# A change to a kernel

A Trainium2 kernel in raw Bass. Each change is traced through the code before it is run; then its result is given, and at the end why.

## The inputs

From the reference program:

~~~python
kernel_name = 'mk_adaln_d2_jaxref_r8_d8c63c'
~~~

The reference program's inputs, by name, type and shape:

~~~text
L0_attn_x: float32 [16, 256, 128]
L0_attn_Wattn: float32 [128, 384]
L0_attn_battn: float32 [384]
L0_attn_Wproj: float32 [128, 128]
L0_attn_bproj: float32 [128]
L0_attn_embk: float32 [128, 8]
L0_attn_embv: float32 [128, 8]
L0_ffn_gate_w: float32 [128, 8]
L0_ffn_c_fc: float32 [8, 128, 512]
L0_ffn_fc_bias: float32 [8, 1, 512]
L0_ffn_c_proj: float32 [8, 512, 128]
L0_ffn_proj_bias: float32 [8, 1, 128]
L0_c: float32 [16, 128]
L0_wmod: float32 [128, 768]
L1_attn_wq: float32 [128, 128]
L1_attn_bq: float32 [128]
L1_attn_wk: float32 [128, 128]
L1_attn_bk: float32 [128]
L1_attn_wv: float32 [128, 128]
L1_attn_bv: float32 [128]
L1_attn_wo: float32 [128, 128]
L1_attn_bo: float32 [128]
L1_attn_wi1: float32 [64, 128]
L1_attn_bi1: float32 [64]
L1_attn_wi2: float32 [1, 64]
L1_attn_bi2: float32 [1]
L1_ffn_Wr: float32 [128, 8]
L1_ffn_br: float32 [8]
L1_ffn_Wi: float32 [8, 128, 512]
L1_ffn_bi: float32 [8, 512]
L1_ffn_Wg: float32 [8, 128, 512]
L1_ffn_bg: float32 [8, 512]
L1_ffn_Wo: float32 [8, 512, 128]
L1_ffn_bo: float32 [8, 128]
L1_ffn_gamma: float32 [8, 128]
L1_ffn_beta: float32 [8, 128]
L1_c: float32 [16, 128]
L1_wmod: float32 [128, 768]
~~~

## The kernel

This version passes the check below. Parts that the changes do not touch are left out, as marked.

~~~python
from contextlib import ExitStack
import concourse.bass as bass
from concourse import mybir
ALU = mybir.AluOpType
ACT = mybir.ActivationFunctionType
AX = mybir.AxisListType
F32 = mybir.dt.float32
I32 = mybir.dt.int32
U32 = mybir.dt.uint32
BF16 = mybir.dt.bfloat16
P = 128
B, T, C, H = 16, 256, 128, 16
# ... lines 13 to 26 left out
def view(ap, offset, dims):
    return bass.AP(ap.tensor, ap.offset + offset, [list(ap.ap[0])] + dims)
def wait(eng, sem, value):
    if isinstance(value, int) and value <= 0:
        return
    eng.wait_ge(sem, value)
def phase_semaphore(nc, k, name):
# ... lines 34 to 48 left out
def norm_phase(nc, k, name, layer, beside, r, counted):
    with ExitStack() as ctx:
        def sb(n, s, dt=F32):
            return ctx.enter_context(nc.sbuf_tensor(n + name, s, dt))
        def sem(n):
            return phase_semaphore(nc, k, n + name)
# ... lines 55 to 58 left out
        ps_out = ctx.enter_context(nc.psum_tensor("ps_out" + name, [P, 2, CH], F32))
        ps_rows = ctx.enter_context(nc.psum_tensor("ps_rows" + name, [P, 3, CH], F32))
# ... lines 61 to 149 left out
        def _(act):
# ... lines 151 to 154 left out
            def normalise(c):
                act.wait_ge(shift_ready, c // 2 + 1)
                wait(act, back, c - 2)
                for j in range(4):
                    t = 4 * c + j
                    m = act.activation(normed[:, c % 3, j * P:(j + 1) * P], k.x[:, t, :], ACT.Identity,
                                       scale=rstd[:, t:t + 1], bias=shift[:, t:t + 1])
                m.then_inc(norm_act, 1)
            def modulate(c):
                act.wait_ge(back, c + 1)
                for s in range(CH // T):
                    b = c * (CH // T) + s
                    m = act.activation(k.hT[:, b * T:(b + 1) * T], ps_out[:, c % 2, s * T:(s + 1) * T], ACT.Identity,
                                       scale=k.mod[:, layer, 3, b:b + 1], bias=k.mod[:, layer, 2, b:b + 1])
                m.then_inc(h_ready, 1)
            def copy_rows(c):
                act.wait_ge(rows_turned, 2 * c + 1)
                act.activation(r.rows[:, 4 * c:4 * c + 2, :], ps_rows[:, 2 * c % 3, 0:2 * (C + E)].rearrange("p (j c) -> p j c", j=2),
                               ACT.Copy).then_inc(r.rows_act, 1)
# ... lines 174 to 211 left out
def open_phase(nc, d, k, a):
    with ExitStack() as ctx:
        def sb(n, s, dt=F32):
            return ctx.enter_context(nc.sbuf_tensor(n, s, dt))
        def sem(n):
            return phase_semaphore(nc, k, n)
# ... lines 218 to 233 left out
        ps_g = ctx.enter_context(nc.psum_tensor("ps_g0", [P, 2, CH], F32))
        ps_h = ctx.enter_context(nc.psum_tensor("ps_h0", [P, 2, CH], F32))
        ps_q = ctx.enter_context(nc.psum_tensor("ps_q0", [P, CH], F32))
        ps_k = ctx.enter_context(nc.psum_tensor("ps_k0", [P, CH], F32))
        ps_v = ctx.enter_context(nc.psum_tensor("ps_v0", [P, CH], F32))
        ps_m = ctx.enter_context(nc.psum_tensor("ps_m0", [P, CH], F32))
# ... lines 240 to 428 left out
        def _(act):
            def modulate(n):
# ... lines 431 to 433 left out
                for s in range(CH // T):
                    b = n * (CH // T) + s
                    m = act.activation(k.hT[:, b * T:(b + 1) * T], ps_h[:, n % 2, s * T:(s + 1) * T], ACT.Identity,
                                       scale=k.mod[:, 0, 1, b:b + 1], bias=k.mod[:, 0, 0, b:b + 1])
# ... lines 438 to 442 left out
            def normalise(n):
                act.wait_ge(shift_ready, n + 1)
                wait(act, back, n - 1)
                for j in range(4):
                    t = 4 * n + j
                    m = act.activation(normed[:, n % 2, j * P:(j + 1) * P], x_rows[:, t, :], ACT.Identity,
                                       scale=rstd[:, t:t + 1], bias=shift[:, t:t + 1])
# ... lines 450 to 454 left out
            act.activation(cond_exp[:, :, :], cond[:, :, :], ACT.Exp, scale=-1.0).then_inc(exp_ready, 1)
# ... lines 456 to 465 left out
            act.activation(flip_v[:, :], ps_v[:, P:P + HD], ACT.Copy).then_inc(flip_copied, 1)
# ... lines 467 to 555 left out
def rel_attention_phase(nc, k, a):
    with ExitStack() as ctx:
        def sb(n, s, dt=F32):
            return ctx.enter_context(nc.sbuf_tensor(n, s, dt))
        def sem(n):
            return phase_semaphore(nc, k, n)
# ... lines 562 to 570 left out
        gates, wproj = sb("gates0", [P, 2, 2, C]), sb("wproj_b0", [P, 2, C])
        stats = sb("stats_x0", [P, 2, 6])
        warm = sb("warm1", [P, 1])
        ps_s = ctx.enter_context(nc.psum_tensor("ps_s", [P, GROUPS, CH], F32))
        ps_t = ctx.enter_context(nc.psum_tensor("ps_t", [P, 2, CH], F32))
        ps_r = ctx.enter_context(nc.psum_tensor("ps_r", [P, CH], F32))
        ps_y = ctx.enter_context(nc.psum_tensor("ps_y", [P, 2, T], F32))
# ... lines 578 to 580 left out
        inv_copied, y_ready, projd, added = (sem(n) for n in ("inv_copied", "y_ready", "projd", "added"))
# ... lines 582 to 618 left out
        def _(sp):
            def gate_rows(b):
                wait(sp, wproj_ready, b - 1)
                wait(sp, x_biased, b - 1)
                sp.dma_start(gates[:, b % 2, :, :], bass.AP(k.gate_dram.tensor, 6 * C * b, [[0, P], [1, 2 * C]])).then_inc(gates_in[b % 2], 16)
# ... lines 624 to 634 left out
        def _(pool):
# ... lines 636 to 648 left out
            def gate_weights(b):
                pool.wait_ge(gates_in[b % 2], 16 * (b // 2 + 1))
                wait(pool, projd, b - 1)
                pool.tensor_tensor(wproj[:, b % 2, :], a.wproj[:, :], gates[:, b % 2, 0, :], ALU.mult).then_inc(wproj_ready, 1)
                xs = k.x[:, 2 * b:2 * b + 2, :]
                pool.tensor_tensor(xs, xs, view(gates[:, b % 2, 1, :], 0, [[0, 2], [1, C]]), ALU.add).then_inc(x_biased, 1)
# ... lines 655 to 681 left out
        def _(pe):
# ... lines 683 to 709 left out
            def turn(m, part):
# ... lines 711 to 713 left out
                for u in range(part * half, min(n, half + part * half)):
# ... lines 715 to 734 left out
            def values(b, half):
                pe.wait_ge(copied, copies(NP * b + 2 * half + 2))
                pe.wait_ge(v_ready, b + 1)
                if half == 0:
                    wait(pe, added, b)
# ... lines 740 to 809 left out
        def _(dve):
# ... lines 811 to 831 left out
            def add(b):
                dve.wait_ge(projd, b + 1)
                dve.wait_ge(x_biased, b + 1)
                xs = k.x[:, 2 * b:2 * b + 2, :]
                dve.tensor_tensor(xs, ps_y[:, 0, :].rearrange("p (u c) -> p u c", u=2), xs, ALU.add).then_inc(added, 1)
            def statistics(b):
                dve.wait_ge(added, b + 1)
# ... lines 839 to 849 left out
                    shift(m)
                if m == 0:
                    dve.memset(probT[P // 2:P, 0, :, 0:2, :], 0.0)
                    dve.memset(probT[P // 2:P, 2, :, 0:2, :], 0.0).then_inc(low_clear, 1)
                if j == 0 and b >= 2:
                    normalize(b - 2)
                if exists(m - 1):
                    row_sums(m - 1)
                if j == 0 and 1 <= b <= B:
                    invert(b - 1)
                if j == 0 and b >= 2:
                    add(b - 2)
                if j == 1 and b >= 2:
                    statistics(b - 2)
            statistics(B - 1)
        @block.scalar
        def _(act):
            def exp(m):
                act.wait_ge(subbed, m + 1)
                p_ = split(prob[:, m % 2, 0, :], m)
                act.activation(p_, p_, ACT.Exp).then_inc(expd, 1)
            def copy(m):
                j, t = m % NP, turns(m)
                for unit in units(m):
                    act.wait_ge(turned, t + 1)
                    for row, to, n, ch, s in unit:
                        act.activation(probT[to:to + n, store(m, ch), :, (2 * j + s) % 4, :],
                                       ps_t[row:row + n, t % 2, :].rearrange("p (g c) -> p g c", g=GROUPS),
                                       ACT.Copy).then_inc(copied, 1)
                    t += 1
            def copy_rel(m):
                act.wait_ge(rel_done, m + 1)
                wait(act, rel_masked, m - 2)
                act.activation(rel_raw[:, m % 3, :], ps_r[:, 0:T], ACT.Copy).then_inc(rel_copied, 1)
            act.activation(warm[:, :], k.eps[:, 0:1], ACT.Exp)
            for m in range(STEPS):
                b, j = place(m)
                if m == 1:
                    act.wait_ge(low_clear, 1)
                if exists(m - 1):
                    copy(m - 1)
                if exists(m - 2):
                    copy_rel(m - 2)
                if exists(m):
                    exp(m)
KEPT = max(1, int(T * 0.3))
def sparse_loads(sp, d, a):
    def column(name, n):
        return d[name].rearrange("(p o) -> p o", o=1)[0:n, :]
    for i, name in enumerate(("wq", "wk", "wv", "wo")):
        sp.dma_start(a.w_rows[:, i, :], d["L1_attn_" + name]).then_inc(a.w_in, 16)
    sp.dma_start(a.wi1_rows[:, :], d["L1_attn_wi1"]).then_inc(a.w_in, 16)
    sp.dma_start(a.bq[:, :], column("L1_attn_bq", P), allow_slow_non_contiguous=True).then_inc(a.w_in, 16)
    sp.dma_start(a.bi1[:, :], column("L1_attn_bi1", C // 2), allow_slow_non_contiguous=True).then_inc(a.w_in, 16)
    sp.dma_start(a.wi2[:, :], d["L1_attn_wi2"].rearrange("o p -> p o"), allow_slow_non_contiguous=True).then_inc(a.w_in, 16)
    sp.dma_start(a.bi2[:, :], bass.AP(d["L1_attn_bi2"].tensor, 0, [[0, P], [1, 1]]),
                 allow_slow_non_contiguous=True).then_inc(a.w_in, 16)
    for i, name in enumerate(("bk", "bv")):
        sp.dma_start(a.bkv[:, i * C:(i + 1) * C],
                     bass.AP(d["L1_attn_" + name].tensor, 0, [[0, P], [1, C]])).then_inc(a.w_in, 16)
    sp.wait_ge(a.w_in, 16 * 11)
TINY = 2.0 ** -126
def middle_phase(nc, k, r, a):
    with ExitStack() as ctx:
        def sb(n, s, dt=F32):
            return ctx.enter_context(nc.sbuf_tensor(n, s, dt))
        def sem(n):
            return phase_semaphore(nc, k, n)
        w_T = sb("w_T1", [P, 3 * C])
        wi1_T = sb("wi1_T", [P, C // 2])
# ... lines 920 to 926 stand in the diff
        std, rstd, shift = sb("std1", [P, NT]), sb("rstd1", [P, NT]), sb("shift1", [P, NT])
        normed = sb("normed1", [P, 2, CH])
        hT = sb("hT1", [P, 2, CH])
        hid = sb("hid1", [C // 2, 2, CH])
        imp_row = sb("imp_row", [P, NTOK])
        imp_col = sb("imp_col", [P, NT])
        compared = sb("compared", [P, 4, T])
        ps_out = ctx.enter_context(nc.psum_tensor("ps_out1", [P, CH], F32))
        ps_q = ctx.enter_context(nc.psum_tensor("ps_q1", [P, CH], F32))
# ... lines 936 to 941 stand in the diff
        rstd_ready, shift_ready, norm_done = sem("rstd_ready_m"), sem("shift_ready_m"), sem("norm_done_m")
        back, h_ready, const_ready = sem("back_m"), sem("h_ready_m"), sem("const_ready_m")
        w_turned, w_copied, wi2_ready, pool_step = sem("w_turned1"), sem("w_copied1"), sem("wi2_ready"), sem("pool_step_m")
        q_ready, kv_ready, hid_ready, imp_ready = sem("q_ready1"), sem("kv_ready1"), sem("hid_ready1"), sem("imp_ready1")
        q_copied, kv_copied, hid_copied, imp_copied = sem("q_copied1"), sem("kv_copied1"), sem("hid_copied1"), sem("imp_copied1")
        col_turned, col_ready, ranked, bq_ready = sem("col_turned"), sem("col_ready"), sem("ranked"), sem("bq_ready")
        block = ctx.enter_context(nc.Block())
        STEPS = NCH + 5
        def chunk(n):
            return 0 <= n < NCH
        @block.sync
        def _(sp):
            for n in range(LEAD, NCH):
                choice_rows(sp, k, r, n)
# ... lines 956 to 973 stand in the diff
            step(pool.memset(a.head_mask[:, :], 1.0))
            for p in range(4):
                m = a.head_mask[4 * HD * p:4 * HD * (p + 1), :]
                step(pool.affine_select(out=m, in_=m, compare_op=ALU.is_ge, fill=0.0, base=0,
                                        pattern=[[-HD, 4]], channel_multiplier=1))
                step(pool.affine_select(out=m, in_=m, compare_op=ALU.is_ge, fill=0.0, base=HD - 1,
                                        pattern=[[HD, 4]], channel_multiplier=-1))
# ... lines 981 to 987 stand in the diff
                pe.wait_ge(norm_done, n + 1)
                wait(pe, h_ready, n)
                for j in range(4):
                    m = pe.transpose(ps_out[:, j * P:(j + 1) * P], normed[:, n % 2, j * P:(j + 1) * P], k.ident[:, :])
                m.then_inc(back, 1)
            def hidden(n):
                pe.wait_ge(h_ready, n + 1)
                wait(pe, imp_copied, n)
                pe.matmul(ps_i[0:C // 2, :], wi1_T[:, :], hT[:, n % 2, :], start=True, stop=True).then_inc(hid_ready, 1)
            def queries(n):
                wait(pe, q_copied, n)
                pe.matmul(ps_q[:, :], w_T[:, 0:C], hT[:, n % 2, :], start=True, stop=True).then_inc(q_ready, 1)
            def keys_values(n, g):
                wait(pe, kv_copied, 2 * n + g)
                for j in range(2):
                    m = pe.matmul(ps_kv[:, j * 2 * C:(j + 1) * 2 * C], hT[:, n % 2, (2 * g + j) * P:(2 * g + j + 1) * P],
                                  w_T[:, C:3 * C], start=True, stop=True)
                m.then_inc(kv_ready, 1)
            def importance(n):
                pe.wait_ge(hid_copied, n + 1)
                pe.matmul(ps_i[:, :], wi2_rep[:, :], hid[:, n % 2, :], start=True, stop=True).then_inc(imp_ready, 1)
            def columns(n):
                pe.wait_ge(imp_copied, n + 1)
                wait(pe, col_ready, n)
                for j in range(4):
                    t = 4 * n + j
                    m = pe.transpose(ps_col[:, j:j + 1], imp_row[0:1, t * P:(t + 1) * P], k.ident[0:1, 0:1])
                m.then_inc(col_turned, 1)
            for i in range(4):
                pe.transpose(ps_q[:, i * C:(i + 1) * C], a.w_rows[:, i, :], k.ident[:, :])
            pe.transpose(ps_kv[:, 0:C // 2], a.wi1_rows[:, :], k.ident[0:C // 2, 0:C // 2]).then_inc(w_turned, 1)
            for i in range(STEPS):
                if i == 3:
                    pe.wait_ge(w_copied, 3)
                    pe.wait_ge(wi2_ready, 1)
                if chunk(i - 3):
                    hidden(i - 3)
                    queries(i - 3)
                if chunk(i - 2):
                    to_columns(i - 2)
                if chunk(i - 4):
                    columns(i - 4)
                if chunk(i - 3):
                    keys_values(i - 3, 0)
                    importance(i - 3)
                if chunk(i - 3):
                    keys_values(i - 3, 1)
        @block.scalar
# ... lines 1036 to 1045 stand in the diff
                               bias=k.eps[:, 0:1]).then_inc(std_ready, 1)
            def normalize(n):
                act.wait_ge(shift_ready, n + 1)
                wait(act, back, n - 1)
                for j in range(4):
                    t = 4 * n + j
                    m = act.activation(normed[:, n % 2, j * P:(j + 1) * P], k.x[:, t, :], ACT.Identity,
                                       scale=rstd[:, t:t + 1], bias=shift[:, t:t + 1])
                m.then_inc(norm_done, 1)
            def modulate(n):
                act.wait_ge(back, n + 1)
                wait(act, kv_ready, 2 * (n - 1))
                for s in range(CH // T):
                    b = n * (CH // T) + s
                    m = act.activation(hT[:, n % 2, s * T:(s + 1) * T], ps_out[:, s * T:(s + 1) * T], ACT.Identity,
                                       scale=k.mod[:, 1, 1, b:b + 1], bias=k.mod[:, 1, 0, b:b + 1])
                m.then_inc(h_ready, 1)
            def rectify(n):
                act.wait_ge(hid_ready, n + 1)
                wait(act, imp_ready, n - 1)
                act.activation(hid[:, n % 2, :], ps_i[0:C // 2, :], ACT.Relu, bias=a.bi1[:, 0:1]).then_inc(hid_copied, 1)
            def queries(n):
                act.wait_ge(q_ready, n + 1)
                act.activation(a.qT[:, n * CH:(n + 1) * CH], ps_q[:, :], ACT.Identity, scale=QK_SCALE,
                               bias=a.bq[:, 0:1]).then_inc(q_copied, 1)
            def importance(n):
                act.wait_ge(imp_ready, n + 1)
                act.activation(imp_row[:, n * CH:(n + 1) * CH], ps_i[:, :], ACT.Identity, bias=a.bi2[:, 0:1]).then_inc(imp_copied, 1)
            act.wait_ge(w_turned, 1)
            act.activation(w_T[:, :], ps_q[:, 0:3 * C], ACT.Copy).then_inc(w_copied, 1)
            act.activation(a.wo_T[:, :], ps_q[:, 3 * C:4 * C], ACT.Copy).then_inc(w_copied, 1)
            act.activation(wi1_T[:, :], ps_kv[:, 0:C // 2], ACT.Copy).then_inc(w_copied, 1)
            weigh(0)
            weigh(1)
            act.wait_ge(bq_ready, 1)
            for i in range(STEPS):
                if chunk(i - 3):
                    rectify(i - 3)
                    queries(i - 3)
                if chunk(i - 2):
                    modulate(i - 2)
                if chunk(i + 2):
                    weigh(i + 2)
                if chunk(i - 3):
                    importance(i - 3)
                if chunk(i - 1):
                    deviation(i - 1)
                    normalize(i - 1)
# ... lines 1094 to 1099 stand in the diff
                for j in range(4):
                    m = dve.bn_stats(stats[:, j, :], k.x[:, 4 * n + j, :])
                m.then_inc(stats_ready, 1)
                dve.wait_ge(stats_ready, n + 1)
                dve.nop(nofuse=True)
                for j in range(4):
                    m = dve.bn_aggr(moments[:, 4 * n + j, :], stats[:, j, :])
# ... lines 1107 to 1117 stand in the diff
                dve.reciprocal(rstd[:, c], std[:, c]).then_inc(rstd_ready, 1)
                dve.wait_ge(rstd_ready, n + 1)
                dve.scalar_tensor_tensor(out=shift[:, c], in0=moments[:, c, 0], scalar=-1.0, in1=rstd[:, c],
                                         op0=ALU.mult, op1=ALU.mult).then_inc(shift_ready, 1)
            def keys_values(n, g):
                u = 2 * n + g
                dve.wait_ge(kv_ready, u + 1)
                dve.tensor_tensor(a.kv[:, 2 * u:2 * u + 2, :], ps_kv[:, :].rearrange("p (j c) -> p j c", j=2),
                                  view(a.bkv[:, :], 0, [[0, 2], [1, 2 * C]]), ALU.add).then_inc(kv_copied, 1)
            def rank(n):
                dve.wait_ge(col_turned, n + 1)
                if n == 0:
                    dve.wait_ge(const_ready, 1)
                dve.tensor_copy(imp_col[:, 4 * n:4 * n + 4], ps_col[:, 0:4]).then_inc(col_ready, 1)
                dve.wait_ge(col_ready, n + 1)
                wait(dve, ranked, n)
                dve.nop(nofuse=True)
                for j in range(4):
                    t = 4 * n + j
                    m = dve.scalar_tensor_tensor(out=compared[:, j, :], in0=imp_row[:, t // 2 * T:(t // 2 + 1) * T],
                                                 scalar=imp_col[:, t:t + 1], in1=before[:, t % 2, :],
                                                 op0=ALU.subtract, op1=ALU.is_gt, accum_out=a.rank[:, t:t + 1])
                m.then_inc(ranked, 1)
            dve.tensor_scalar(wi2_rep[:, :], k.ones[0:C // 2, :], a.wi2[:, 0:1], None, ALU.mult).then_inc(wi2_ready, 1)
            dve.tensor_scalar(a.bq[:, :], a.bq[:, :], QK_SCALE, None, ALU.mult).then_inc(bq_ready, 1)
            dve.wait_ge(w_copied, 3)
            weigh(0)
            for i in range(STEPS):
                if chunk(i - 4):
                    keys_values(i - 4, 1)
                if chunk(i - 5):
                    rank(i - 5)
                if chunk(i - 3):
                    keys_values(i - 3, 0)
                if chunk(i - 1):
                    statistics(i - 1)
                if chunk(i + 1):
                    weigh(i + 1)
                if chunk(i - 1):
                    invert(i - 1)
FLAT = 4 * KEPT
CHUNKS = -(-FLAT // P)
def flat_rows(c):
    return min(P, FLAT - P * c)
def flat_pieces():
    pieces = []
    for h in range(4):
        r = 0
        while r < KEPT:
            c, at = divmod(KEPT * h + r, P)
            n = min(KEPT - r, P - at)
            pieces.append((h, r, n, c, at))
            r += n
    return pieces
def sparse_attention_phase(nc, k, a):
    with ExitStack() as ctx:
        def sb(n, s, dt=F32):
            return ctx.enter_context(nc.sbuf_tensor(n, s, dt))
        def sem(n):
            return phase_semaphore(nc, k, n)
        select = sb("select", [P, 2, 2, KEPT])
        k_diag = sb("k_diag", [P, 2, 4, KEPT])
        v_rows = sb("v_rows1", [KEPT, 2, C])
        k_rows = sb("k_rows1", [P, 2, KEPT])
        v_flat = sb("v_flat1", [P, 3, CHUNKS, 4, 4 * HD])
        prob = sb("prob1", [P, 2, 4, 4, KEPT])
        neg_max = sb("neg_max1", [P, 2, 4, 4])
        probT = sb("probT1", [P, 2, CHUNKS, 4, T])
        row_sum, row_inv = sb("row_sum1", [P, 2, 2, H]), sb("row_inv1", [P, 2, 2, H])
        inv_wide, inv_y = sb("inv_wide1", [P, 2, 2, H, HD]), sb("inv_y1", [P, T])
        y_T, upd = sb("y_T1", [P, 2, T]), sb("upd1", [P, 2, T])
        gates, wo = sb("gates1", [P, B, 2, C]), sb("wo_b1", [P, 2, C])
        ps_s = ctx.enter_context(nc.psum_tensor("ps_s1", [P, 4, CH], F32))
        ps_t = ctx.enter_context(nc.psum_tensor("ps_t1", [P, 2, CH], F32))
        ps_y = ctx.enter_context(nc.psum_tensor("ps_y1", [P, 2, T], F32))
        ps_g = ctx.enter_context(nc.psum_tensor("ps_g1", [P, CH], F32))
# ... lines 1194 to 1197 left out
        gated, added, biased = sem("gated1"), sem("added1"), sem("biased1")
# ... lines 1199 to 1210 left out
        def _(sp):
            sp.dma_start(gates[:, :, :, :].rearrange("p b i c -> p b (i c)"),
                         bass.AP(k.gate_dram.tensor, 3 * C, [[0, P], [6 * C, B], [1, 2 * C]])).then_inc(gates_in, 16)
            sp.wait_ge(values_clear, 1)
            for b in range(B):
                sp.wait_ge(v_ready, b + 1)
                wait(sp, gated, b - 2)
# ... lines 1218 to 1221 left out
        def _(pe):
# ... lines 1223 to 1250 left out
            def values(b, parts):
                pe.wait_ge(copied, 2 * CHUNKS * (b + 1))
                pe.wait_ge(v_in[b % 2], 16 * len(pieces) * (b // 2 + 1))
                wait(pe, gated, b)
# ... lines 1255 to 1319 left out
        def _(act):
            def split_values(b):
# ... lines 1322 to 1324 left out
                act.activation(k_rows[:, b % 2, :], ps_g[:, k_at:k_at + KEPT], ACT.Copy).then_inc(k_copied, 1)
                if b >= 2:
                    act.wait_ge(v_in[b % 2], 16 * len(pieces) * (b // 2))
                act.activation(v_rows[:, b % 2, :], ps_g[0:KEPT, v_at:v_at + C], ACT.Copy).then_inc(v_ready, 1)
# ... lines 1329 to 1332 left out
            def copy(m):
                b, u = m // 2, m % 2
                for c in range(CHUNKS):
                    t, n = CHUNKS * m + c, flat_rows(c)
                    act.wait_ge(turned, t + 1)
                    act.activation(probT[0:n, b % 2, c, :, u * P:(u + 1) * P],
                                   ps_t[0:n, t % 2, :].rearrange("p (g q) -> p g q", g=4), ACT.Copy).then_inc(copied, 1)
            def copy_inv(b):
                act.wait_ge(y_done, b + 1)
                act.activation(inv_y[:, :], ps_y[:, 1, :], ACT.Copy).then_inc(inv_copied, 1)
            def gate(b):
                act.wait_ge(projd, b + 1)
                wait(act, added, b - 1)
                act.activation(upd[:, b % 2, :], ps_y[:, 0, :], ACT.Copy).then_inc(gated, 1)
            split_values(0)
            act.wait_ge(probs_clear, 1)
            for m in range(ROUNDS + 3):
# ... lines 1350 to 1356 left out
                if u == 0 and b >= 2:
                    gate(b - 2)
# ... lines 1359 to 1361 left out
        def _(pool):
# ... lines 1363 to 1378 left out
            def gate_weights(b):
# ... lines 1380 to 1382 left out
                pool.tensor_tensor(wo[:, b % 2, :], a.wo_T[:, :], gates[:, b, 0, :], ALU.mult).then_inc(wo_ready, 1)
                xs = k.x[:, 2 * b:2 * b + 2, :]
                pool.tensor_tensor(xs, xs, view(gates[:, b, 1, :], 0, [[0, 2], [1, C]]), ALU.add).then_inc(biased, 1)
            def add(b):
                pool.wait_ge(gated, b + 1)
                pool.wait_ge(biased, b + 1)
                xs = k.x[:, 2 * b:2 * b + 2, :]
                pool.tensor_tensor(xs, xs, upd[:, b % 2, :].rearrange("p (u c) -> p u c", u=2), ALU.add).then_inc(added, 1)
# ... lines 1391 to 1419 left out
KT = TOPK * NT
# ... lines 1421 to 1462 left out
def route_phase(nc, k, r, name, biased, capacity, weights):
    with ExitStack() as ctx:
        def sb(n, s, dt=F32):
            return ctx.enter_context(nc.sbuf_tensor(n + name, s, dt))
        def sem(n):
            return phase_semaphore(nc, k, n + name)
# ... lines 1469 to 1490 left out
        part_f = sb("part_f", [P, 2, KT])
# ... lines 1492 to 1497 left out
        ps = ctx.enter_context(nc.psum_tensor("ps_route" + name, [P, 3, CH], F32))
# ... lines 1499 to 1532 left out
        def _(act):
            act.wait_ge(gap_ready, 1)
            act.activation(gap[:, :], gap[:, :], ACT.Exp).then_inc(exp_ready, 1)
            for n in range(KT):
# ... lines 1537 to 1539 left out
                act.activation(column_hit[:, n % (2 * GROUP), :], column_eq[:, n // GROUP % 2, n % GROUP, :], ACT.Copy,
                               scale=choice_id[:, n:n + 1]).then_inc(column_ready, 1)
            act.wait_ge(placed, KT)
            act.activation(owner_T[:, :], ps[0:SC, 2, 0:P], ACT.Copy).then_inc(owner_copied, 1)
        @block.vector
        def _(dve):
# ... lines 1546 to 1574 left out
            step(dve.reciprocal(r.weight[:, 0:NT], best[:, :]))
            step(dve.tensor_tensor(r.weight[:, NT:KT], r.weight[:, 0:NT], gap[:, :], ALU.mult))
# ... lines 1577 to 1606 left out
            step(dve.tensor_copy(part_f[:, :, :], part_i[:, :, :]))
            for g in range(KT // GROUP):
                wait(dve, column_ready, GROUP * (g - 1))
                dve.tensor_tensor(column_eq[:, g % 2, :, :], view(column[:, :], 0, [[0, GROUP], [1, SC]]),
                                  view(part_f[:, 0, :], GROUP * g, [[1, GROUP], [0, SC]]), ALU.is_equal).then_inc(eq_ready, 1)
                wait(dve, placed, GROUP * (g - 1))
                dve.tensor_tensor(lane_hit[:, g % 2, :, :], view(lane[:, :], 0, [[0, GROUP], [1, P]]),
                                  view(part_f[:, 1, :], GROUP * g, [[1, GROUP], [0, P]]), ALU.is_equal).then_inc(lane_ready, 1)
# ... lines 1615 to 1623 left out
            if capacity is not None:
                step(dve.scalar_tensor_tensor(out=r.weight[:, :], in0=keep[:, :], scalar=float(capacity), in1=r.weight[:, :],
# ... lines 1626 to 1639 left out
def choice_rows(sp, k, r, n):
    for c in range(TOPK):
        first = c * NT + 4 * n
        sp.dma_start(r.got[:, c, 4 * n:4 * n + 4, :],
                     k.y_dram.rearrange("(n p) c -> p n c", p=P)[:, first:first + 4, :]).then_inc(r.rows_in[n], 16)
def expert_phase(nc, k, r, name, weights, gated, ahead):
# ... lines 1646 to 1649 left out
    with ExitStack() as ctx:
        def sb(n, s, dt=F32):
            return ctx.enter_context(nc.sbuf_tensor(n + name, s, dt))
        def sem(n):
            return phase_semaphore(nc, k, n + name)
# ... lines 1655 to 1661 left out
        act2 = sb("act2", [P, 2, FK, XS]) if gated else None
        y = sb("y", [P, UNROLL, 2, C])
        ps_x = ctx.enter_context(nc.psum_tensor("ps_x" + name, [P, CH], F32))
        ps_h = ctx.enter_context(nc.psum_tensor("ps_h" + name, [P, nf, 2, 2, XS], F32))
        ps_o = ctx.enter_context(nc.psum_tensor("ps_o" + name, [P, 2, CH], F32))
        if gated:
# ... lines 1668 to 1689 left out
        def _(sp):
            if gated:
# ... lines 1692 to 1704 left out
            sp.dma_start(r.gates[:, :, :], bass.AP(k.gate_dram.tensor, r.gates_at, [[0, P], [6 * C, B], [1, C]])).then_inc(r.gates_in, 16)
# ... lines 1706 to 1710 left out
        def _(pe):
# ... lines 1712 to 1732 left out
            def second_layer(j):
                s = j % UNROLL
                pe.wait_ge(g_ready if gated else act_ready, 2 * j + 2)
                wait(pe, out_read if gated else y_ready, j - 1)
# ... lines 1737 to 1749 left out
        def _(act):
            def copy_weights(n):
# ... lines 1752 to 1755 left out
                act.activation(fc[:, s, :, :].rearrange("p l f -> p (l f)"), r.fc[:, bass.ds(e, 1), :, :].rearrange("p o l f -> p (o l f)"), ACT.Copy)
                act.activation(fc_bias[:, s, :], fc_biases[:, bass.ds(e, 1), :, :].rearrange("p o l f -> p (o l f)"), ACT.Copy)
                act.activation(proj[:, s, :, :].rearrange("p f c -> p (f c)"), r.proj[:, bass.ds(e, 1), :, :].rearrange("p o f c -> p (o f c)"),
                               ACT.Copy).then_inc(w_copied, 1)
            if resident:
                act.wait_ge(r.weights_in, 16 * E * (nf + 1))
                act.wait_ge(tables_in, 16 * (nf * FK + nr))
                if gated:
# ... lines 1764 to 1766 left out
            for n in range(-1, XTILES + 1):
                if exists(n):
# ... lines 1769 to 1771 left out
                    for g in range(2):
                        for l in range(nf):
# ... lines 1774 to 1776 left out
                            for f in (2 * g, 2 * g + 1):
                                m = act.activation(out[:, slot % 2, f, 0:w], ps_h[:, l, g, f % 2, 0:w],
                                                   ACT.Tanh if l else ACT.Gelu, scale=0.5 if l else 1.0,
# ... lines 1780 to 1782 left out
                if exists(n):
                    act.wait_ge(x_turned, n + 1)
                    wait(act, fc_ready, 2 * nf * (n - 1))
                    act.activation(x_T[:, n % 2, 0:P * halves(n)], ps_x[:, 0:P * halves(n)], ACT.Copy).then_inc(x_copied, 1)
# ... lines 1787 to 1789 left out
        def _(dve):
            dve.wait_ge(tables_in, 16 * (nf * FK + nr))
            if gated:
                dve.tensor_scalar(fc_biases[:, :, 1, :], fc_biases[:, :, 1, :], 0.5, None, ALU.mult).then_inc(halved, 1)
            def gate(n, g):
                slot, w = n % 2, P * halves(n)
                dve.wait_ge(act_ready, 4 * n + 2 * g + 2)
                a1 = act1[:, slot, 2 * g:2 * g + 2, 0:w]
                dve.scalar_tensor_tensor(out=a1, in0=act2[:, slot, 2 * g:2 * g + 2, 0:w], scalar=1.0, in1=a1,
                                         op0=ALU.add, op1=ALU.mult).then_inc(g_ready, 1)
# ... lines 1800 to 1831 left out
                    m = dve.bn_aggr(moments[:, s % 2, h, :], stats[:, h, :])
                m.then_inc(var_ready, 1)
            def normalize(j, gamma, beta):
                s = j % UNROLL
                dve.wait_ge(inv_ready, j + 1)
                y_free(j)
                for h in range(halves(j)):
                    m = dve.scalar_tensor_tensor(out=y[:, s, h, :], in0=cen[:, s % 2, h, :], scalar=moments[:, s % 2, h, 0:1],
                                                 in1=gamma, op0=ALU.subtract, op1=ALU.mult)
                m.then_inc(scaled, 1)
                dve.wait_ge(scaled, j + 1)
                for h in range(halves(j)):
                    m = dve.scalar_tensor_tensor(out=y[:, s, h, :], in0=y[:, s, h, :], scalar=inv_std[:, s % 2, h:h + 1],
                                                 in1=beta, op0=ALU.mult, op1=ALU.add)
                m.then_inc(y_ready, 1)
            held = {}
            for j in range(-1, XTILES + 1):
                if gated:
                    if exists(j):
                        held[j] = rows(j)
                    if exists(j + 1):
                        gate(j + 1, 0)
                    if exists(j):
                        residual(j, held[j][0])
                    if exists(j + 1):
                        gate(j + 1, 1)
                    if exists(j - 1):
                        normalize(j - 1, held[j - 1][1], held[j - 1][2])
                elif exists(j):
                    finish(j)
        @block.gpsimd
        def _(pool):
            if gated:
                pool.memset(exponent[:, :], -0.5).then_inc(exponent_ready, 1)
                pool.wait_ge(exponent_ready, 1)
            def gather(j):
                slot = j % ROWS
                for h in range(halves(j)):
                    c = first_half(j) + h
                    pool.indirect_dma_start(out=x_rows[:, slot, h, :], out_offset=None, in_=k.h_dram,
                                            in_offset=bass.IndirectOffsetOnAxis(ap=r.token[:, c:c + 1], axis=0)).then_inc(x_in[slot], 16)
            def scatter(j):
                slot = j % UNROLL
                pool.wait_ge(y_ready, j + 1)
                pool.nop(nofuse=True)
                for h in range(halves(j)):
                    c = first_half(j) + h
                    pool.indirect_dma_start(out=k.y_dram, out_offset=bass.IndirectOffsetOnAxis(ap=r.dest[:, c:c + 1], axis=0),
                                            in_=y[:, slot, h, :], in_offset=None).then_inc(stored[slot], 16)
            for j in range(ROWS):
                gather(j)
            for j in range(XTILES + 1):
                if not gated and exists(j - 1):
                    scatter(j - 1)
                if gated and exists(j):
                    pool.wait_ge(var_ready, j + 1)
                    pool.tensor_tensor(inv_std[:, j % 2, 0:halves(j)], moments[:, j % 2, 0:halves(j), 1], exponent[:, 0:halves(j)], ALU.pow).then_inc(inv_ready, 1)
                if exists(j + ROWS):
                    if gated:
                        pool.wait_ge(out_read, j + 1)
                        pool.nop(nofuse=True)
                    elif j == 0:
                        pool.wait_ge(x_turned, j + 1)
                        pool.nop(nofuse=True)
                    gather(j + ROWS)
                if gated and exists(j - 1):
                    scatter(j - 1)
def final_phase(nc, d, k, r):
    with ExitStack() as ctx:
        def sb(n, s, dt=F32):
            return ctx.enter_context(nc.sbuf_tensor(n, s, dt))
# ... lines 1903 to 1909 stand in the diff
        block = ctx.enter_context(nc.Block())
        def chunk(n):
            return 0 <= n < NCH
        @block.scalar
        def _(act):
            for n in range(NCH):
                act.wait_ge(rows_in[n], 16 * TOPK)
                wait(act, both_ready, 4 * (n - 2))
                for j in range(4):
                    t = 4 * n + j
                    act.activation(part[:, n % 3, j, :], got[:, 0, t, :], ACT.Copy, scale=r.weight[:, t:t + 1]).then_inc(part_ready, 1)
        @block.vector
# ... lines 1922 to 1930 stand in the diff
                dve.wait_ge(gated, n + 1)
                xs = k.x[:, 4 * n:4 * n + 4, :]
                dve.tensor_tensor(xs, xs, both[:, n % 3, :, :], ALU.add).then_inc(added, 1)
            for i in range(NCH + 1):
                if chunk(i):
                    weigh(i)
                if chunk(i - 1):
                    add(i - 1)
        @block.gpsimd
        def _(pool):
            pool.wait_ge(gates_in, 16)
            for n in range(NCH):
                pool.wait_ge(both_ready, 4 * (n + 1))
                y = view(both[:, n % 3, 0, :], 0, [[2 * C, 2], [C, 2], [1, C]])
                pool.tensor_tensor(y, y, view(gates[:, 2 * n, :], 0, [[C, 2], [0, 2], [1, C]]), ALU.mult).then_inc(gated, 1)
        @block.sync
        def _(sp):
            for n in range(LEAD, NCH):
                choice_rows(sp, k, r, n)
            out = d["out"].rearrange("(n p) c -> p n c", p=P)
            for n in range(NCH):
                sp.wait_ge(added, n + 1)
                sp.dma_start(out[:, 4 * n:4 * n + 4, :], k.x[:, 4 * n:4 * n + 4, :]).then_inc(stored, 16)
            sp.wait_ge(stored, 16 * NCH)
def experts(nc, d, k, name, layer, gate_w, gate_b, capacity, weights, gated, ahead, then):
    with ExitStack() as ctx:
        def sb(n, s, dt=F32):
            return ctx.enter_context(nc.sbuf_tensor(n + name, s, dt))
        r = Place()
        r.weight, r.expert = sb("weight", [P, KT]), sb("expert", [P, XTILES], I32)
        r.token, r.dest = sb("token", [P, SC], I32), sb("dest", [P, SC], I32)
        r.resident = True
        if r.resident:
            r.fc, r.proj = sb("fc_all", [P, E, len(weights.fc), FF]), sb("proj_all", [P, E, FK, C])
        r.fc_biases, r.out_rows = sb("fc_biases", [P, E, len(weights.fc), FK]), sb("out_rows", [P, len(weights.rows), E, C])
        with ExitStack() as early:
            def tb(n, s):
                return early.enter_context(nc.sbuf_tensor(n + name, s, F32))
            k.hT = tb("hT", [P, NTOK])
            r.w, r.bias, r.prio, r.later = tb("gate_w", [P, E]), tb("gate_b", [P, E]), tb("prio", [P, E]), tb("earlier", [P, P])
            r.steps, r.tile_no = tb("steps", [P, E, MAXH]), tb("tile_no", [P, XTILES, E])
            r.lane, r.column = tb("lane", [P, P]), tb("column", [P, SC])
            r.choice_id = tb("choice_id", [P, KT])
            r.slot_id = tb("slot_id", [P, SC])
            r.rows = tb("h_rows", [P, NT, C + E])
            norm_phase(nc, k, "_n" + name, layer, route_tables(nc, k, r, name, gate_w, gate_b, weights), r, layer == 0)
            route_phase(nc, k, r, name, gate_b is not None, capacity, weights)
        r.got = sb("got", [P, TOPK, NT, C])
        r.gates, r.gates_in, r.gates_at = sb("gates", [P, B, C]), phase_semaphore(nc, k, "gates_in_" + name), (3 * layer + 2) * C
        r.rows_in = [phase_semaphore(nc, k, f"rows_in{n}_" + name) for n in range(NCH)]
        expert_phase(nc, k, r, "_x" + name, weights, gated, ahead)
        then(r)
def layer0_experts(nc, d, k, ahead, then):
    w = Place()
    w.fc = [(d["L0_ffn_c_fc"], d["L0_ffn_fc_bias"].rearrange("e o f -> (e o) f"))]
    w.proj = d["L0_ffn_c_proj"]
    w.rows = [d["L0_ffn_proj_bias"]]
    experts(nc, d, k, "_m0", 0, d["L0_ffn_gate_w"], None, CAPACITY, w, False, ahead, then)
def layers_between(nc, d, k):
    with ExitStack() as ctx:
        def sb(n, s, dt=F32):
            return ctx.enter_context(nc.sbuf_tensor(n, s, dt))
        a = Place()
        a.qT, a.kv = sb("qT1", [P, NTOK]), sb("kv1", [P, NT, 2 * C])
        a.wo_T = sb("wo_T", [P, C])
        a.rank, a.places = sb("rank", [P, NT]), sb("places", [P, KEPT])
        a.head_mask = sb("head_mask1", [P, 4])
        with ExitStack() as early:
            def tb(n, s):
                return early.enter_context(nc.sbuf_tensor(n, s, F32))
# ... lines 2001 to 2024 left out
        def sb(n, s, dt=F32):
            return ctx.enter_context(nc.sbuf_tensor(n, s, dt))
# ... lines 2027 to 2040 left out
        def sb(n, s, dt=F32):
            return ctx.enter_context(nc.sbuf_tensor(n, s, dt))
# ... lines 2043 to 2090 left out
~~~

## The check

Each version is built for the chip and then run in the instruction-level simulator with its race detector on. The run must end, and the outputs must be finite and agree with the reference within bounds. A version can fail by a data race, a semaphore race, a deadlock, NaN or inf, wrong values, a read of memory that it has not written, or a refusal by the build. The simulator fills memory that was never written with NaN and refuses most reads of bytes that still belong to an earlier tile.

## Change 1, to the kernel above

~~~diff
--- before.py
+++ after.py
@@ -920,7 +920,6 @@
         wi2_rep = sb("wi2_rep", [C // 2, P])
         before = sb("before", [P, 2, T])
         got, rows_in = r.got, r.rows_in
-        part = sb("part", [P, 3, 4, C])
         both = sb("both", [P, 2, 4, C])
         stats = sb("stats1", [P, 4, 6])
         moments = k.moments
@@ -936,6 +935,7 @@
         ps_kv = ctx.enter_context(nc.psum_tensor("ps_kv1", [P, CH], F32))
         ps_i = ctx.enter_context(nc.psum_tensor("ps_i1", [P, CH], F32))
         ps_col = ctx.enter_context(nc.psum_tensor("ps_col1", [P, CH], F32))
+        part = ctx.enter_context(nc.psum_tensor("ps_part1", [P, 2, 4, C], F32))
         part_ready, both_ready, gated, added = sem("part_ready"), sem("both_ready"), sem("gated_m"), sem("added0")
         gates, gates_in = r.gates, r.gates_in
         stats_ready, var_ready, std_ready = sem("stats_ready_m"), sem("var_ready_m"), sem("std_ready_m")
@@ -956,18 +956,13 @@
         @block.gpsimd
         def _(pool):
             step = Chain(pool, pool_step)
-            def add(n):
+            def gate(n):
                 pool.wait_ge(both_ready, 4 * (n + 1))
                 if n == 0:
                     pool.wait_ge(gates_in, 16)
-                y = both[:, n % 2, :, :]
-                pool.tensor_tensor(view(both[:, n % 2, 0, :], 0, [[2 * C, 2], [C, 2], [1, C]]),
-                                   view(both[:, n % 2, 0, :], 0, [[2 * C, 2], [C, 2], [1, C]]),
-                                   view(gates[:, 2 * n, :], 0, [[C, 2], [0, 2], [1, C]]), ALU.mult).then_inc(gated, 1)
-                pool.wait_ge(gated, n + 1)
-                xs = k.x[:, 4 * n:4 * n + 4, :]
-                pool.tensor_tensor(xs, xs, y, ALU.add).then_inc(added, 1)
-            add(0)
+                y = view(both[:, n % 2, 0, :], 0, [[2 * C, 2], [C, 2], [1, C]])
+                pool.tensor_tensor(y, y, view(gates[:, 2 * n, :], 0, [[C, 2], [0, 2], [1, C]]), ALU.mult).then_inc(gated, 1)
+            gate(0)
             step(pool.memset(before[:, :, :], -TINY))
             step(pool.affine_select(out=before[:, :, :], in_=before[:, :, :], compare_op=ALU.is_gt, fill=0.0, base=0,
                                     pattern=[[P, 2], [-1, T]], channel_multiplier=1))
@@ -981,7 +976,7 @@
             pool.iota(a.places[:, :], [[1, KEPT]], base=0, channel_multiplier=0,
                       allow_small_or_imprecise_dtypes=True).then_inc(const_ready, 1)
             for n in range(1, NCH):
-                add(n)
+                gate(n)
         @block.tensor
         def _(pe):
             def to_columns(n):
@@ -1036,10 +1031,10 @@
         def _(act):
             def weigh(n):
                 act.wait_ge(rows_in[n], 16 * TOPK)
-                wait(act, both_ready, 4 * (n - 2))
+                wait(act, both_ready, 4 * (n - 1))
                 for j in range(4):
                     t = 4 * n + j
-                    act.activation(part[:, n % 3, j, :], got[:, 0, t, :], ACT.Copy, scale=r.weight[:, t:t + 1]).then_inc(part_ready, 1)
+                    act.activation(part[:, n % 2, j, :], got[:, 0, t, :], ACT.Copy, scale=r.weight[:, t:t + 1]).then_inc(part_ready, 1)
             def deviation(n):
                 act.wait_ge(var_ready, n + 1)
                 act.activation(std[:, 4 * n:4 * n + 4], moments[:, 4 * n:4 * n + 4, 1], ACT.Sqrt,
@@ -1094,6 +1089,9 @@
         @block.vector
         def _(dve):
             def statistics(n):
+                dve.wait_ge(gated, n + 1)
+                xs = k.x[:, 4 * n:4 * n + 4, :]
+                dve.tensor_tensor(xs, xs, both[:, n % 2, :, :], ALU.add).then_inc(added, 1)
                 dve.wait_ge(added, n + 1)
                 wait(dve, var_ready, n)
                 dve.nop(nofuse=True)
@@ -1107,11 +1105,11 @@
                 m.then_inc(var_ready, 1)
             def weigh(n):
                 wait(dve, added, n - 1)
+                dve.wait_ge(part_ready, 4 * (n + 1))
                 for j in range(4):
                     t = 4 * n + j
-                    dve.wait_ge(part_ready, t + 1)
                     dve.scalar_tensor_tensor(out=both[:, n % 2, j, :], in0=got[:, 1, t, :], scalar=r.weight[:, NT + t:NT + t + 1],
-                                             in1=part[:, n % 3, j, :], op0=ALU.mult, op1=ALU.add).then_inc(both_ready, 1)
+                                             in1=part[:, n % 2, j, :], op0=ALU.mult, op1=ALU.add).then_inc(both_ready, 1)
             def invert(n):
                 c = slice(4 * n, 4 * n + 4)
                 dve.wait_ge(std_ready, n + 1)
@@ -1903,7 +1901,7 @@
         def sem(n):
             return phase_semaphore(nc, k, n)
         got, rows_in = r.got, r.rows_in
-        part = sb("part_f", [P, 3, 4, C])
+        part = ctx.enter_context(nc.psum_tensor("ps_part_f", [P, 3, 4, C], F32))
         both = sb("both_f", [P, 3, 4, C])
         part_ready, both_ready, gated, added = sem("part_ready_f"), sem("both_ready_f"), sem("gated_f"), sem("added_f")
         gates, gates_in, stored = r.gates, r.gates_in, sem("stored_f")
@@ -1922,9 +1920,9 @@
         def _(dve):
             def weigh(n):
                 wait(dve, added, n - 2)
+                dve.wait_ge(part_ready, 4 * (n + 1))
                 for j in range(4):
                     t = 4 * n + j
-                    dve.wait_ge(part_ready, t + 1)
                     dve.scalar_tensor_tensor(out=both[:, n % 3, j, :], in0=got[:, 1, t, :], scalar=r.weight[:, NT + t:NT + t + 1],
                                              in1=part[:, n % 3, j, :], op0=ALU.mult, op1=ALU.add).then_inc(both_ready, 1)
             def add(n):
~~~

### Trace

1. Hunks in order.
 - Middle phase: SBUF `part` [P,3,4,C] is dropped, and PSUM `ps_part1` [P,2,4,C] appears after `ps_col`.
 - Pool: `add(n)` becomes `gate(n)`. It keeps the multiply with `gated`, and loses its own wait on `gated` and the `k.x` addition with `added`.
 - Scalar `weigh`: the wait drops from `4 * (n - 2)` to `4 * (n - 1)`, and the slot is now `n % 2`.
 - Vector `statistics`: it gains a wait on `gated`, the `k.x` addition and the `added` increment.
 - Vector `weigh`: one wait `part_ready >= 4 * (n + 1)` comes before the loop, slot `n % 2`.
 - Final phase: `part` becomes PSUM `ps_part_f` [P,3,4,C], and vector `weigh` gets the same hoisted wait.

2. Does PSUM have room? In the middle phase `ps_out1`, `ps_q1`, `ps_kv1`, `ps_i1` and `ps_col1` are [P, CH] fp32 with CH = 512, so one 2 KiB bank each, five banks. `ps_part1` is 2*4*128*4 = 4096 bytes, two banks, total 7 of 8. The final phase takes 3*4*128*4 = 6144 bytes, three banks. Both phases run through `then(r)`, after `expert_phase` has closed its ExitStack, and `experts` itself opens only SBUF tensors. A PSUM tensor held by outer code is improbable, because `rel_attention_phase` opens `ps_s` with GROUPS banks, `ps_t` two, `ps_r` one and `ps_y` one; GROUPS is defined in a part left out. SBUF use only shrinks.

3. Are the operands legal? The scalar engine writes `part` as fp32, a 4-byte dtype, as the Trainium skill's PSUM page demands. The vector `scalar_tensor_tensor` has `in0=got` in SBUF and `in1=part` in PSUM, so only one tensor input is from PSUM; its scalar pointer and output are in SBUF. The pool touches `both` and `gates`, both SBUF. The new vector addition has `xs` [P,4,C] and `both[:, n % 2, :, :]` [P,4,C], all SBUF and all starting at partition 0.

4. Can the scalar engine and vector engine meet in one PSUM bank? A collision goes by bank and quadrant, not by bytes, so each slot has to be handed over whole. One slot is 4*128*4 = 2048 bytes, exactly one bank.
 - n = 0: the scalar engine writes bank slot 0 four times, `part_ready` = 4. The vector engine waits for 4 and then reads. No further write to slot 0 comes before `weigh(2)`.
 - n = 2: the scalar engine waits `both_ready >= 4`, so all four reads of chunk 0 have completed.
 - n = 5: the wait is 16, chunks 0 to 3 read, and slot 1 last held chunk 3.
 - n = 7 (NCH = 4096/512 = 8): the wait is 24, chunks 0 to 5 read, slot 1 last held chunk 5.
 
 The vector side for n = 5 waits `part_ready >= 24`, all writes of chunks 0 to 5. With the old per-j wait a read of j = 0 could have run beside a write of j = 1 in the same bank; the hoisted wait rules that out.

5. The final phase has three slots, each one bank. The scalar engine keeps `4 * (n - 2)`: n = 3 waits for 4, chunk 0 read; n = 7 waits for 20, chunks 0 to 4 read, and slot 1 last held chunk 4. The vector engine waits for 4 up to 32. No bank is shared in time.

6. Does the tighter scalar wait make a cycle in the middle phase?
 - Before the loops: the scalar engine runs `weigh(0)` and `weigh(1)` with waits of at most 0, plus `rows_in`. The vector engine increments `bq_ready`, waits `w_copied`, and runs `weigh(0)` on part_ready 4.
 - i = 0: scalar `weigh(2)` needs both_ready 4, already supplied. Vector `weigh(1)` needs part_ready 8 and no `added`.
 - i = 1: vector `statistics(0)` needs `gated` 1. Pool `gate(0)` needs both_ready 4 and `gates_in`. Vector `weigh(2)` needs added 1, just made by itself, and part_ready 12 from scalar i = 0. Scalar `weigh(3)` needs both_ready 8 from vector i = 0. Then `deviation(0)` needs var_ready 1, and vector `invert(0)` gets std_ready 1.
 - i = 4: scalar `weigh(6)` needs 20, vector `weigh(4)` from i = 3. Vector `weigh(5)` needs added 4, from `statistics(3)` earlier in the same trip, and part_ready 24 from scalar i = 3.
 - Last: vector `statistics(7)` at i = 8 needs gated 8. Pool `gate(7)` needs both_ready 32, from vector `weigh(7)` at i = 6.
 
 Every need points to an earlier trip or an earlier line. The pool's mask work stands between `gate(0)` and `gate(1)` and waits only on its own chain, with `gates_in` already met.

7. Could the new vector wait on `gated` stall the tensor engine path? At i = 4 the vector engine runs `keys_values(0, 1)` and `keys_values(1, 0)` before `statistics(3)`. `gate(3)` needs only `weigh(3)`, made at i = 2. `keys_values(0, 1)` needs `kv_ready` 2, given at tensor i = 3 after `importance(0)`, which needs scalar `rectify(0)`. Scalar i = 3 has `weigh(5)` wanting 16, vector `weigh(3)` at i = 2. Nothing there closes a loop.

8. Removed from the pool: `pool.wait_ge(gated, n + 1)`. It ordered the multiply before the pool's addition. The addition has moved, and `dve.wait_ge(gated, n + 1)` now orders it. Can `gate(n)` and `gate(n + 1)` both be in flight and blur the count? The queue is FIFO, and an instruction completes when all cores have drained, so counts come in order. The two touch different slots of `both`. `gate(n + 2)` follows vector `weigh(n + 2)`, whose `wait(dve, added, n - 1)`, read with n + 2, requires added n + 1, hence gated n + 1. Does `gate(0)` disturb the following `step(...)` work? The first step writes `before`, which `gate(0)` does not touch, and its chain wait also covers `gate(0)`, ahead of the `a.head_mask` work.

9. Vector hazards on its own queue. The vector page warns that DRAIN does not make a same-engine read-after-write safe. The addition writes `k.x` and `bn_stats` reads it: `dve.wait_ge(added, n + 1)` and a `nop` stand between. `weigh(n)` overwrites `both[n % 2]` after added n - 1, which covers the addition of chunk n - 2. The addition reads what `weigh(n)` wrote; `gated` n + 1 follows both_ready 4(n + 1). `added` is now incremented and awaited only by the vector engine.

10. Other readers of `k.x`: scalar `normalize(n)` waits `shift_ready`, which follows var_ready and so added n + 1. In-place input and output in the addition coincide exactly. `got[:, 1]` needs `rows_in`; the scalar engine waits 16*TOPK before raising `part_ready`, and the vector engine now waits for all of the chunk. Arithmetic is the same as before, x plus the gated sum.

11. Weighing. The riskiest new access is the scalar write into a PSUM bank that the vector engine has been reading. `wait(act, both_ready, 4 * (n - 1))`, together with `dve.wait_ge(part_ready, 4 * (n + 1))`, closes it. The parts left out hold the semaphore helper and phase-boundary code, used as before. No fault was found, so the forecast is that the version passes.

Verdict before the run: it passes the check (chance of passing: 93 in 100).

### Result

The version passed the check. It also gave the right result on a Trainium2 chip.

## Why change 1 passed

A near version failed with a data race:

~~~text
PsumBankConflict: PSUM bank conflict (core 0): DVE READ(ps_part1) and the earlier Activation WRITE(ps_part1) both use PSUM bank 5, partitions 0-31, and nothing orders them: the earlier instruction is Activation instruction #807 and engine DVE is only synchronized with Activation instructions through #804.
Prior Instruction I-14871 : ACT Activation out=[dt.float32@ps_part1_set+384:[[1024, 128], [1, 128]]] in=[dt.float32@got_m0_set+384:[[8192, 128], [1, 128]], 0, dt.float32@weight_m0_set+3:[[64, 128], [1, 1]], 0] func=ActivationFunctionType.Copy  update:S[part_ready]++1
[cut]
~~~

From that version to this one:

~~~diff
--- before.py
+++ after.py
@@ -1106,7 +1106,7 @@
             def weigh(n):
                 wait(dve, added, n - 1)
+                dve.wait_ge(part_ready, 4 * (n + 1))
                 for j in range(4):
                     t = 4 * n + j
-                    dve.wait_ge(part_ready, t + 1)
                     dve.scalar_tensor_tensor(out=both[:, n % 2, j, :], in0=got[:, 1, t, :], scalar=r.weight[:, NT + t:NT + t + 1],
                                              in1=part[:, n % 2, j, :], op0=ALU.mult, op1=ALU.add).then_inc(both_ready, 1)
@@ -1921,7 +1921,7 @@
             def weigh(n):
                 wait(dve, added, n - 2)
+                dve.wait_ge(part_ready, 4 * (n + 1))
                 for j in range(4):
                     t = 4 * n + j
-                    dve.wait_ge(part_ready, t + 1)
                     dve.scalar_tensor_tensor(out=both[:, n % 3, j, :], in0=got[:, 1, t, :], scalar=r.weight[:, NT + t:NT + t + 1],
                                              in1=part[:, n % 3, j, :], op0=ALU.mult, op1=ALU.add).then_inc(both_ready, 1)
~~~

The easiest place to break was the PSUM bank shared by the four sub-tiles of one `part` slot. A slot is 4*128*4 = 2048 bytes, one bank. The Scalar engine writes its four sub-tiles one by one, and the Vector engine reads them one by one. The rule comes from the PSUM skill page and the message: two engines must be ordered by bank and quadrant, not by bytes.

`dve.wait_ge(part_ready, 4 * (n + 1))` before the loop makes all four writes complete before the first read. `wait(act, both_ready, 4 * (n - 1))` makes all four reads of chunk n - 2 complete before the slot is written again.

The near version waited `part_ready` at `t + 1`. Its message shows the result at n = 0: the write at `ps_part1_set+384` is j = 3 (`weight_m0_set+3`), instruction #807, while the Vector engine was ordered only through #804. By the spacing of the four writes that is likely j = 0, hence the first read. The bytes differ (0 to 127 against 384 to 511, in elements), but bank 5 is the same.

The kernel before the change kept the wait `t + 1` safely, because `part` was in SBUF, where for these Scalar writes and Vector reads only bytes have to be ordered. The final phase had the same per-j wait on `ps_part_f`; its own conflict was not reported before the run stopped.

The trace in hindsight. The forecast was right. Step 4 decided it: it sized a slot as exactly one bank, checked the reuse at n = 2, 5 and 7, and named the conflict that the old per-j wait would allow, which is what the near version's message reports. Step 5 did the same for three slots. Recounted, one wording is false: step 1 says that the Scalar engine's wait drops from `4 * (n - 2)` to `4 * (n - 1)`, but the value rises by 4, so the wait is stricter, as steps 4 and 6 treat it. Step 2 rested on left-out lines for PSUM held by outer code, and step 11 for the semaphore helper and phase boundaries. The pass settles that PSUM has room, and that the moved addition and the tighter scalar wait bring neither race nor deadlock in the simulator. The chip run gave the right result.

To carry over. When a buffer written piece by piece by one engine and read by another moves from SBUF to PSUM, check that the reader waits for every earlier write into the same bank and quadrant, and the writer for every earlier read there, even where the bytes are disjoint.
